# A change to a kernel

A Trainium2 kernel in Tile for eight cores. Each change is traced through the code before it is run; then its result is given, and at the end why.

## The reference

~~~python
import numpy as np
import jax
import jax.numpy as jnp
def _softmax(x, axis=-1):
    return jax.nn.softmax(x, axis=axis)
def _gelu(x):
    return jax.nn.gelu(x, approximate=True)
def _silu(x):
    return jax.nn.silu(x)
def _sigmoid(x):
    return jax.nn.sigmoid(x)
def _layernorm(x, axis=-1, eps=1e-05):
    m = jnp.mean(x, axis=axis, keepdims=True)
    v = jnp.var(x, axis=axis, keepdims=True)
    return (x - m) / jnp.sqrt(v + eps)
def _scatter_add(tgt, idx, src, axis=0):
    return tgt.at[idx].add(src)
def _segment_sum(src, seg, n):
    return jax.ops.segment_sum(src, seg, n)
kernel_name = 'mk_prb_d1_jaxref_r8_bd8a87'
def setup_float32(seed: int=0):
    np.random.seed(seed)
    _w = jnp.asarray
    def _L0_attn_setup():
        import jax, jax.numpy as jnp
        import numpy as np
        N_EMBD = 128
        BLOCK_SIZE = 256
        B = 8
        LN_EPS = 1e-05
        def _mlp(x, W1, b1, W2, b2):
            h = jax.nn.gelu(x @ W1 + b1, approximate=False)
            return h @ W2 + b2
        key = jax.random.key(0)
        ks = jax.random.split(key, 14)
        C = N_EMBD
        std = 0.02
        d = {'x': jax.random.normal(ks[0], (B, BLOCK_SIZE, C), dtype=jnp.float32)}
        names = ['q', 'k', 'v']
        i = 1
        for n in names:
            d[f'W1{n}'] = jax.random.normal(ks[i], (C, C), dtype=jnp.float32) * std
            i += 1
            d[f'b1{n}'] = jnp.zeros((C,), dtype=jnp.float32)
            d[f'W2{n}'] = jax.random.normal(ks[i], (C, C), dtype=jnp.float32) * std
            i += 1
            d[f'b2{n}'] = jnp.zeros((C,), dtype=jnp.float32)
        d['ln_w'] = jnp.ones((C,), dtype=jnp.float32)
        d['ln_b'] = jnp.zeros((C,), dtype=jnp.float32)
        return d
    _L0_attn_in = _L0_attn_setup()
    def _L0_ffn_setup():
        import jax, jax.numpy as jnp
        import numpy as np
        D = 128
        E = 12
        HS = 2 * D
        HR = 3 * D
        TAU = 1.5
        def _geglu(h):
            a, g = jnp.split(h, 2, axis=-1)
            return a * jax.nn.gelu(g, approximate=False)
        key = jax.random.key(0)
        ks = jax.random.split(key, 12)
        def xavier(k, shape):
            fan_in, fan_out = (shape[-2], shape[-1])
            lim = jnp.sqrt(6.0 / (fan_in + fan_out))
            return jax.random.uniform(k, shape, jnp.float32, -lim, lim)
        x = jax.random.normal(ks[0], (2, 128, D), jnp.float32)
        Ws1 = xavier(ks[1], (D, 2 * HS))
        bs1 = jnp.zeros((2 * HS,), jnp.float32)
        Ws2 = xavier(ks[2], (HS, D))
        bs2 = jnp.zeros((D,), jnp.float32)
        We1 = xavier(ks[3], (E, D, 2 * HR))
        be1 = jnp.zeros((E, 2 * HR), jnp.float32)
        We2 = xavier(ks[4], (E, HR, D))
        be2 = jnp.zeros((E, D), jnp.float32)
        Wr = xavier(ks[5], (D, E))
        br = jnp.zeros((E,), jnp.float32)
        return {'x': x, 'Ws1': Ws1, 'bs1': bs1, 'Ws2': Ws2, 'bs2': bs2, 'We1': We1, 'be1': be1, 'We2': We2, 'be2': be2, 'Wr': Wr, 'br': br}
    _L0_ffn_in = _L0_ffn_setup()
    _d = {'L0_attn_x': _L0_attn_in['x'], 'L0_attn_W1q': _L0_attn_in['W1q'], 'L0_attn_b1q': _L0_attn_in['b1q'], 'L0_attn_W2q': _L0_attn_in['W2q'], 'L0_attn_b2q': _L0_attn_in['b2q'], 'L0_attn_W1k': _L0_attn_in['W1k'], 'L0_attn_b1k': _L0_attn_in['b1k'], 'L0_attn_W2k': _L0_attn_in['W2k'], 'L0_attn_b2k': _L0_attn_in['b2k'], 'L0_attn_W1v': _L0_attn_in['W1v'], 'L0_attn_b1v': _L0_attn_in['b1v'], 'L0_attn_W2v': _L0_attn_in['W2v'], 'L0_attn_b2v': _L0_attn_in['b2v'], 'L0_attn_ln_w': _L0_attn_in['ln_w'], 'L0_attn_ln_b': _L0_attn_in['ln_b'], 'L0_ffn_Ws1': _L0_ffn_in['Ws1'], 'L0_ffn_bs1': _L0_ffn_in['bs1'], 'L0_ffn_Ws2': _L0_ffn_in['Ws2'], 'L0_ffn_bs2': _L0_ffn_in['bs2'], 'L0_ffn_We1': _L0_ffn_in['We1'], 'L0_ffn_be1': _L0_ffn_in['be1'], 'L0_ffn_We2': _L0_ffn_in['We2'], 'L0_ffn_be2': _L0_ffn_in['be2'], 'L0_ffn_Wr': _L0_ffn_in['Wr'], 'L0_ffn_br': _L0_ffn_in['br']}
    _x0 = _d['L0_attn_x']
    _d['L0_attn_x'] = jax.random.normal(jax.random.fold_in(jax.random.key(0), 1), (8, 512, 128), dtype=_x0.dtype)
    del _x0
    return _d
def reference_float32(L0_attn_x, L0_attn_W1q, L0_attn_b1q, L0_attn_W2q, L0_attn_b2q, L0_attn_W1k, L0_attn_b1k, L0_attn_W2k, L0_attn_b2k, L0_attn_W1v, L0_attn_b1v, L0_attn_W2v, L0_attn_b2v, L0_attn_ln_w, L0_attn_ln_b, L0_ffn_Ws1, L0_ffn_bs1, L0_ffn_Ws2, L0_ffn_bs2, L0_ffn_We1, L0_ffn_be1, L0_ffn_We2, L0_ffn_be2, L0_ffn_Wr, L0_ffn_br):
    def _L0_attn_ref(x, W1q, b1q, W2q, b2q, W1k, b1k, W2k, b2k, W1v, b1v, W2v, b2v, ln_w, ln_b):
        import jax, jax.numpy as jnp
        import numpy as np
        N_EMBD = 128
        BLOCK_SIZE = 256
        B = 8
        LN_EPS = 1e-05
        def _mlp(x, W1, b1, W2, b2):
            h = jax.nn.gelu(x @ W1 + b1, approximate=False)
            return h @ W2 + b2
        Bsz, T, C = x.shape
        q = _mlp(x, W1q, b1q, W2q, b2q)
        k = _mlp(x, W1k, b1k, W2k, b2k)
        v = _mlp(x, W1v, b1v, W2v, b2v)
        scale = np.sqrt(N_EMBD * BLOCK_SIZE).astype(np.float32)
        scores = jnp.einsum('bid,bjd->bij', q, k) / scale
        mask = jnp.tril(jnp.ones((T, T), dtype=scores.dtype))
        scores = scores * mask
        out = jnp.einsum('bij,bjd->bid', scores, v)
        mu = jnp.mean(out, axis=-1, keepdims=True)
        var = jnp.mean(jnp.square(out - mu), axis=-1, keepdims=True)
        out = (out - mu) * jax.lax.rsqrt(var + LN_EPS) * ln_w + ln_b
        return out
    def _L0_ffn_ref(x, Ws1, bs1, Ws2, bs2, We1, be1, We2, be2, Wr, br):
        import jax, jax.numpy as jnp
        import numpy as np
        D = 128
        E = 12
        HS = 2 * D
        HR = 3 * D
        TAU = 1.5
        def _geglu(h):
            a, g = jnp.split(h, 2, axis=-1)
            return a * jax.nn.gelu(g, approximate=False)
        B, T, Dm = x.shape
        xf = x.reshape(-1, Dm)
        ys = _geglu(xf @ Ws1 + bs1) @ Ws2 + bs2
        logits = (xf @ Wr + br) / TAU
        top_val, top_idx = jax.lax.top_k(logits, 2)
        top_w = jax.nn.softmax(top_val, axis=-1)
        onehot = jax.nn.one_hot(top_idx, E, dtype=x.dtype)
        w = jnp.einsum('nke,nk->ne', onehot, top_w)
        h = jnp.einsum('nd,edh->enh', xf, We1) + be1[:, None, :]
        act = _geglu(h)
        yE = jnp.einsum('enh,ehd->end', act, We2) + be2[:, None, :]
        yr = jnp.einsum('end,ne->nd', yE, w)
        return (ys + yr).reshape(B, T, Dm)
    x = L0_attn_x
    xn = _layernorm(x, axis=-1)
    x = x + _L0_attn_ref(xn, L0_attn_W1q, L0_attn_b1q, L0_attn_W2q, L0_attn_b2q, L0_attn_W1k, L0_attn_b1k, L0_attn_W2k, L0_attn_b2k, L0_attn_W1v, L0_attn_b1v, L0_attn_W2v, L0_attn_b2v, L0_attn_ln_w, L0_attn_ln_b) + _L0_ffn_ref(xn, L0_ffn_Ws1, L0_ffn_bs1, L0_ffn_Ws2, L0_ffn_bs2, L0_ffn_We1, L0_ffn_be1, L0_ffn_We2, L0_ffn_be2, L0_ffn_Wr, L0_ffn_br)
    return x
_drawn_inputs = setup_float32
def setup_float32(seed=0):
    import zlib
    import numpy as np
    out = dict(_drawn_inputs(seed))
    spreads = {'L0_attn_b1q': (0.0, 0.1),
     'L0_attn_b2q': (0.0, 0.1),
     'L0_attn_b1k': (0.0, 0.1),
     'L0_attn_b2k': (0.0, 0.1),
     'L0_attn_b1v': (0.0, 0.1),
     'L0_attn_b2v': (0.0, 0.1),
     'L0_attn_ln_w': (1.0, 0.2),
     'L0_attn_ln_b': (0.0, 0.1),
     'L0_ffn_bs1': (0.0, 0.1),
     'L0_ffn_bs2': (0.0, 0.1),
     'L0_ffn_be1': (0.0, 0.272),
     'L0_ffn_be2': (0.0, 0.1),
     'L0_ffn_br': (0.0, 0.1)}
    factors = {'L0_attn_W1v': 2.769}
    for name, (base, spread) in spreads.items():
        noise = np.random.default_rng([zlib.crc32(name.encode()), seed]).standard_normal(out[name].shape)
        drawn = base * np.exp(spread * noise) if base else spread * noise
        out[name] = jnp.asarray(drawn.astype(out[name].dtype))
    for name, factor in factors.items():
        out[name] = (out[name] * factor).astype(out[name].dtype)
    return out
def setup_inputs():
    return {k: jnp.asarray(v).astype(jnp.bfloat16) for k, v in setup_float32(0).items()}
def reference(**inputs):
    out = reference_float32(**{k: v.astype(jnp.float32) for k, v in inputs.items()})
    return jax.tree.map(lambda v: v.astype(jnp.bfloat16), out)
~~~

## The kernel

This version passes the check below. Parts that the changes do not touch are left out, as marked.

~~~python
import numpy as np
import concourse.bass as bass
import concourse.replica_groups as rg
from concourse import mybir
from concourse.ap import dram_disjoint_views
from concourse.libnrt import PhysicalAddress
BF = mybir.dt.bfloat16
F32 = mybir.dt.float32
AF = mybir.ActivationFunctionType
OP = mybir.AluOpType
ET = mybir.EngineType
E = 12
C = 128
TAU = 1.5
SCALE = float(1.0 / np.sqrt(np.float32(128 * 256)))
WIN = ((0, 64), (0, 96), (32, 128), (64, 128))
REACH = ((0, 1), (0, 1, 2), (1, 2, 3), (2, 3))
X = 32
def input_shard_spec():
    return {"L0_attn_x": (("core_a", "core_b", "hbm"), None, None)}
def _rank_phys(arm, r):
    return rg.logical_to_physical_core_id(arm.logical - arm.logical % 8 + r, arm.node_id_4)
def kernel(tc, ins, outs):
    nc = tc.nc
    out = outs[0]
    A = {k[len("L0_attn_"):]: v for k, v in ins.items() if k.startswith("L0_attn_")}
    Fn = {k[len("L0_ffn_"):]: v for k, v in ins.items() if k.startswith("L0_ffn_")}
    v, s, g, t_, sy = nc.vector, nc.scalar, nc.gpsimd, nc.tensor, nc.sync
# ... lines 29 to 33 left out
    ):
        def pt(name, tag=None, shape=(128, 512), dt=F32):
            return pp.tile(list(shape), dt, name=name, tag="bank", bufs=6)
        ordered = tc.manual_schedule(engines={ET.PE, ET.Activation, ET.DVE, ET.Pool, ET.SP})
        ordered.__enter__()
        x = cp.tile([128, 4, 128], BF, name="x")
        sy.dma_start(out=x[:].rearrange("p (u j) d -> p u j d", j=2), in_=A["x"][0].rearrange("(u p j) d -> p u j d", p=128, j=2))
        be1 = cp.tile([128, 768], BF, name="be1")
        rows = cp.tile([128, 128], BF, name="rows")
        brows = cp.tile([128, 128], BF, name="brows")
        onesb = cp.tile([128, 128], BF, name="onesb")
        mhalf = cp.tile([128, 4], F32, name="mhalf")
        nones = cp.tile([128, 128], BF, name="nones")
        P = wp.tile([128, 4, 6, 128, 2], BF, name="P")
        v.memset(onesb[:], 1.0)
        v.memset(mhalf[:], -0.5)
        v.memset(nones[:], -1.0)
        v.memset(rows[:], 0.0)
        v.memset(brows[:], 0.0)
        for t, (a, b) in enumerate(WIN):
            if a:
                v.memset(P[:, t, :, 0:a, :], 0.0)
            if b < 128:
                v.memset(P[:, t, :, b:128, :], 0.0)
        Px = wp.tile([128, 2, 128], BF, name="Px")
        ax = wp.tile([128, 3, 128], BF, name="ax")
        offs = cp.tile([128, 5, E], BF, name="offs")
        thr = cp.tile([128, 9], F32, name="thr")
        BD = cp.tile([128, 4, 128], BF, name="BD")
        wcat = cp.tile([128, 4, 32], BF, name="wcat")
        v.memset(wcat[:], 0.0)
        v.memset(wcat[:, 0, E:E + 2], 1.0)
        zero = onesb[:].unsqueeze(1)
        s.activation(out=be1[:].rearrange("p (a b) -> p a b", b=128), in_=zero.to_broadcast([128, 6, 128]), func=AF.Copy, scale=0.0)
        s.activation(out=BD[:], in_=zero.to_broadcast([128, 4, 128]), func=AF.Copy, scale=0.0)
        s.activation(out=ax[:], in_=zero.to_broadcast([128, 3, 128]), func=AF.Copy, scale=0.0)
        R = {n: k for k, n in enumerate(("b1v", "b1q", "b1k", "b2q", "b2k", "bs1"))}
        B = {"b2v": 0}
        def load_row(eng, n, src):
            k = src[:].shape[0] // 128
            tile, r = (rows, R[n]) if n in R else (brows, B[n])
            eng.dma_start(out=tile[r:r + k, :], in_=src[:].rearrange("(r p) -> r p", p=128))
        Wr = cp.tile([128, E], BF, name="Wr")
        br = cp.tile([128, E], BF, name="br")
        W = {n: cp.tile([128, 128], BF, name=n) for n in ("W1q", "W1k", "W1v", "W2q", "W2k", "W2v")}
        sy.dma_start(out=Wr[:], in_=Fn["Wr"][:, :])
        sy.dma_start(out=br[:], in_=Fn["br"][:].partition_broadcast(128))
        load_row(sy, "b1k", A["b1k"])
        load_row(sy, "bs1", Fn["bs1"])
        for n in ("W1q", "W1k", "W1v"):
            sy.dma_start(out=W[n][:], in_=A[n][:, :])
        for n in ("b2q", "b2k"):
            load_row(sy, n, A[n])
        for n in ("W2q", "W2k", "W2v"):
            sy.dma_start(out=W[n][:], in_=A[n][:, :])
        sy.dma_start(out=be1[0:E, :], in_=Fn["be1"][:, :])
        Ws1 = cp.tile([128, 2, 2, 128], BF, name="Ws1")
        sy.dma_start(out=Ws1[:], in_=Fn["Ws1"][:, :].rearrange("d (k j p) -> d k j p", k=2, j=2))
        W1 = cp.tile([128, E, 2, 128, 3], BF, name="W1")
        W2 = cp.tile([128, E, 3, 128], BF, name="W2")
        Ws2 = cp.tile([128, 2, 128], BF, name="Ws2")
        lnw = cp.tile([128, 128], BF, name="lnw")
        def load_w1(a, b):
            sy.dma_start(out=W1[:, a:b], in_=Fn["We1"][a:b].rearrange("e d (k p j) -> d e k p j", k=2, j=3))
        def load_w2(a, b):
            sy.dma_start(out=W2[:, a:b], in_=Fn["We2"][a:b].rearrange("e (p j) d -> p e j d", j=3))
        load_w1(0, 2)
        load_w2(0, 2)
        sy.dma_start(out=Ws2[:], in_=Fn["Ws2"][:, :].rearrange("(j p) d -> p j d", j=2))
        sy.dma_start(out=lnw[:], in_=A["ln_w"][:].partition_broadcast(128))
        load_w1(2, 4)
        load_w2(2, 5)
        load_w1(4, 7)
        load_w2(5, 9)
        load_w1(7, 10)
        load_w2(9, 12)
        load_w1(10, 12)
        for t in range(4):
            sy.dma_start(out=BD[32 * t:32 * t + E, t, :], in_=Fn["be2"][:, :])
        for k, src in enumerate((Fn["bs2"], A["ln_b"])):
            sy.dma_start(out=BD[E + k:E + k + 1, :, :], in_=src[:].rearrange("(o k d) -> o k d", o=1, k=1).to_broadcast([1, 4, 128]))
        W1x = cp.tile([128, 2, 128, 3], BF, name="W1x")
        W2x = cp.tile([128, 3, 128], BF, name="W2x")
        idx = wp.tile([128, 8], mybir.dt.uint32, name="idx")
        warm = cp.tile([128, 4], F32, name="warm")
        s.activation(out=warm[:], in_=mhalf[:], func=AF.Gelu)
        ident = cp.tile([128, 128], BF, name="ident")
        g.affine_select(out=ident[:], in_=onesb[:], pattern=[[-1, 128]], compare_op=OP.is_equal, fill=0.0, base=0, channel_multiplier=1)
        mle = cp.tile([128, 128], BF, name="mle")
        g.affine_select(out=mle[:], in_=onesb[:], pattern=[[1, 128]], compare_op=OP.is_ge, fill=0.0, base=0, channel_multiplier=-1)
        iotaT = cp.tile([128, 512], BF, name="iotaT")
        g.iota(iotaT[:], pattern=[[1, 512]], base=-256, channel_multiplier=0, allow_small_or_imprecise_dtypes=True)
        for n in ("b1v", "b1q"):
            load_row(g, n, A[n])
        own = cp.tile([128, 128], BF, name="own")
        v.scalar_tensor_tensor(out=own[:], in0=ident[:], scalar=129.0, in1=mle[:], op0=OP.mult, op1=OP.subtract)
        cen = cp.tile([128, 128], BF, name="cen")
        v.scalar_tensor_tensor(out=cen[:], in0=onesb[:], scalar=-1.0 / 128, in1=ident[:], op0=OP.mult, op1=OP.add)
        dummy = pt("dummy")
        def spin(n):
            for _ in range(n):
                t_.matmul(dummy[:], lhsT=onesb[:], rhs=nones[:].unsqueeze(1).to_broadcast([128, 4, 128]), start=True, stop=True)
        spin(4)
        smp = pt("smp")
        t_.matmul(smp[:, 0:E], lhsT=cen[:], rhs=Wr[:], start=True, stop=True)
        whl = wp.tile([128, 2, E], BF, name="whl")
        s.copy(out=whl[:, 0, :], in_=smp[:, 0:E])
        xTp = pt("xTp", shape=(128, 4, 128), dt=BF)
        for t in range(4):
            t_.transpose(xTp[:, t, :], x[:, t, :], ident[:])
        xT = wp.tile([128, 512], BF, name="xT")
        s.copy(out=xT[:], in_=xTp[:].rearrange("p t c -> p (t c)"))
        acc = [pp.tile([128, 2, 128], F32, name="acc%d" % u, tag="acc", bufs=2) for u in range(2)]
        for u in range(2):
            t_.matmul(acc[u][:], lhsT=ident[:], rhs=x[:, 2 * u:2 * u + 2, :], start=True, stop=False)
        spin(1)
        st1 = wp.tile([128, 4, 6], F32, name="st1")
        mv1 = wp.tile([128, 4, 2], F32, name="mv1")
        ve1 = wp.tile([128, 4], F32, name="ve1")
        rstd1 = wp.tile([128, 4], F32, name="rstd1")
        bve = wp.tile([128, 4, E], F32, name="bve")
        def stats_of(u):
# ... lines 156 to 160 left out
            v.tensor_scalar(out=ve1[:, hs], in0=mv1[:, hs, 1], scalar1=1e-5, scalar2=None, op0=OP.add)
            g.tensor_tensor(out=rstd1[:, hs], in0=ve1[:, hs], in1=mhalf[:, hs], op=OP.pow)
        def bve_of(u):
            hs = slice(2 * u, 2 * u + 2)
            v.tensor_tensor(out=bve[:, hs], in0=ve1[:, hs].unsqueeze(2).to_broadcast([128, 2, E]), in1=br[:].unsqueeze(1).to_broadcast([128, 2, E]), op=OP.mult)
        stats_of(0)
        v.tensor_tensor(out=whl[:, 1, :], in0=smp[:, 0:E], in1=whl[:, 0, :], op=OP.subtract)
# ... lines 168 to 174 left out
        cat = cp.tile([128, 4, E, 2], BF, name="cat")
        g.iota(cat[:, :, :, 0:1], pattern=[[128, 4], [0, E], [0, 1]], base=-256, channel_multiplier=1, allow_small_or_imprecise_dtypes=True)
        pcol = cp.tile([128, 1], F32, name="pcol")
# ... lines 178 to 184 left out
        cmpv = cp.tile([128, 2, 128, 2], BF, name="cmpv")
        def selr(n):
            return ident[:, B[n]:B[n] + 1].to_broadcast([128, 128])
        nmr1 = wp.tile([128, 4], F32, name="nmr1")
        brs = wp.tile([128, 4, E], F32, name="brs")
        z = wp.tile([128, 4, E], F32, name="z")
        m8 = wp.tile([128, 4, 8], F32, name="m8")
        top = wp.tile([128, 4, 2, E], BF, name="top")
        rk = wp.tile([128, 4, E], BF, name="rk")
        dn = wp.tile([128, 2, E], F32, name="dn")
        xn = wp.tile([128, 4, 128], BF, name="xn")
        xnT = wp.tile([128, 512], BF, name="xnT")
        xnTp = [pt("xnTp%d" % u, shape=(128, 2, 128), dt=BF) for u in range(2)]
        M = top[:, :, 1, :]
        def brs_of(u):
            hs = slice(2 * u, 2 * u + 2)
            v.tensor_tensor(out=brs[:, hs], in0=bve[:, hs], in1=rstd1[:, hs].unsqueeze(2).to_broadcast([128, 2, E]), op=OP.mult)
        def nmr_of(u):
            hs = slice(2 * u, 2 * u + 2)
            v.scalar_tensor_tensor(out=nmr1[:, hs], in0=mv1[:, hs, 0], scalar=-1.0, in1=rstd1[:, hs], op0=OP.mult, op1=OP.mult)
        def z_of(u):
            hs = slice(2 * u, 2 * u + 2)
            v.tensor_tensor(out=z[:, hs], in0=lgp[u][:], in1=brs[:, hs], op=OP.add)
        def max_of(u):
            for t in (2 * u, 2 * u + 1):
                v.max(out=m8[:, t, :], in_=z[:, t, :])
# ... lines 211 to 213 left out
        def xn_of(t):
            s.activation(out=xn[:, t, :], in_=x[:, t, :], func=AF.Identity, bias=nmr1[:, t:t + 1], scale=rstd1[:, t:t + 1])
        def xn_transpose(t):
            t_.transpose(xnTp[t // 2][:, t % 2, :], xn[:, t, :], ident[:])
        def xnT_evac(u):
            s.copy(out=xnT[:, 256 * u:256 * u + 256], in_=xnTp[u][:].rearrange("p t c -> p (t c)"))
# ... lines 220 to 268 left out
        s.copy(out=dn[:], in_=dnp[:])
# ... lines 270 to 274 left out
        dz = wp.tile([128, 4], F32, name="dz")
        g.tensor_tensor(out=dz[:], in0=m8[:, :, 0], in1=m8[:, :, 1], op=OP.subtract)
        dr = wp.tile([128, 4], F32, name="dr")
        g.tensor_tensor(out=dr[:], in0=dz[:], in1=rstd1[:], op=OP.mult)
        th = wp.tile([128, 4], F32, name="th")
# ... lines 280 to 282 left out
        bcol = wp.tile([128, 16], F32, name="bcol")
        s.copy(out=bcol[:], in_=btp[:])
        bep = pt("bep", shape=(128, 6, E), dt=BF)
# ... lines 286 to 289 left out
        becol = wp.tile([128, 6, E], F32, name="becol")
        bqs = wp.tile([128, 1], F32, name="bqs")
        g.tensor_scalar(out=bqs[:], in0=bcol[:, R["b2q"]:R["b2q"] + 1], scalar1=SCALE, scalar2=None, op0=OP.mult)
        w2 = wp.tile([128, 4], F32, name="w2")
        g.tensor_scalar(out=w2[:], in0=th[:], scalar1=-0.5, scalar2=0.5, op0=OP.mult, op1=OP.add)
        e1t = wp.tile([128, 4, E], F32, name="e1t")
        g.tensor_tensor(out=e1t[:], in0=top[:, :, 0, :], in1=th[:].unsqueeze(2).to_broadcast([128, 4, E]), op=OP.mult)
        mw = wp.tile([128, 4, E], F32, name="mw")
# ... lines 298 to 300 left out
        msk = cp.tile([128, 2, 2, 128], BF, name="msk")
# ... lines 302 to 304 left out
        def bc(n, k=0):
            return bcol[:, R[n] + k:R[n] + k + 1]
        hps, hT = {}, {}
        def hid(n):
            hps[n] = pt("h" + n)
            t_.matmul(hps[n][:], lhsT=W["W1" + n][:], rhs=xnT[:], start=True, stop=True)
        def hid_gelu(n):
            hT[n] = wp.tile([128, 512], BF, name="hT" + n)
            s.activation(out=hT[n][:], in_=hps[n][:], func=AF.Gelu, bias=bc("b1" + n))
        xg = wp.tile([128, E, C], BF, name="xg")
        xgp = {}
        def gather(ch, ts):
            if ch not in xgp:
                xgp[ch] = pt("xgp%d" % ch, shape=(128, 6, 32, 2))
            need = REACH[ch]
            for t in ts:
                t_.matmul(xgp[ch][:], lhsT=xn[:, t, :], rhs=P[:, t, :, 32 * ch:32 * ch + 32, :], start=t == need[0], stop=t == need[-1])
        def copy(eng, o, i):
            (eng.copy if eng is s else eng.tensor_copy)(out=o, in_=i)
        def gather_evac(ch, eng):
            copy(eng, xg[:, :, 32 * ch:32 * ch + 32].rearrange("p (g e) c -> p g c e", e=2), xgp[ch][:])
        wTb = {}
        wT = wp.tile([128, 128], BF, name="wT")
        def w_transpose():
            wTb[0] = pt("wTp", shape=(128, 128), dt=BF)
            t_.transpose(wTb[0][:], wcat[:].rearrange("p t e -> p (t e)"), ident[:])
        def w_evac(eng):
            copy(eng, wT[:], wTb[0][:])
        def acc_bias():
            for u in range(2):
                t_.matmul(acc[u][:], lhsT=wT[:], rhs=BD[:, 2 * u:2 * u + 2, :], start=False, stop=False)
        qT = wp.tile([128, 512], BF, name="qT")
        kT = wp.tile([128, 512], BF, name="kT")
        vv = wp.tile([128, 4, 128], BF, name="vv")
        qkv = {}
        def v_mm():
            vps = qkv["v"] = pt("vps")
            t_.matmul(vps[:], lhsT=selr("b2v"), rhs=brows[:].unsqueeze(1).to_broadcast([128, 4, 128]), start=True, stop=False)
            for t in range(4):
                t_.matmul(vps[:, t * 128:(t + 1) * 128], lhsT=hT["v"][:, t * 128:(t + 1) * 128], rhs=W["W2v"][:], start=False, stop=t == 3)
        def v_evac(eng):
            copy(eng, vv[:].rearrange("p t d -> p (t d)"), qkv["v"][:])
        def qk_mm(n):
            qkv[n] = pt(n + "ps")
            t_.matmul(qkv[n][:], lhsT=W["W2" + n][:], rhs=hT[n][:], start=True, stop=True)
        def q_evac(eng):
            if eng is s:
                s.activation(out=qT[:], in_=qkv["q"][:], func=AF.Identity, bias=bqs[:], scale=SCALE)
            else:
                v.tensor_scalar(out=qT[:], in0=qkv["q"][:], scalar1=SCALE, scalar2=bqs[:], op0=OP.mult, op1=OP.add)
        def k_evac(eng):
            if eng is s:
                s.activation(out=kT[:], in_=qkv["k"][:], func=AF.Identity, bias=bc("b2k"))
            else:
                v.tensor_scalar(out=kT[:], in0=qkv["k"][:], scalar1=bc("b2k"), scalar2=None, op0=OP.add)
        tkb = {}
        def slots(es):
            if not tkb:
                tkb[0] = pt("tkp", shape=(128, E, 2))
            tkp = tkb[0]
            for e in es:
                for t in range(4):
                    t_.matmul(tkp[:, e, :], lhsT=P[:, t, e // 2, :, e % 2], rhs=cat[:, t, e, :], start=t == 0, stop=t == 3)
        tk = wp.tile([128, E, 2], F32, name="tk")
        hg, ha, gg, ac, y, PT = {}, {}, {}, {}, {}, {}
        def Hg(e):
            hg[e] = pt("hg", shape=(128, 3, C))
            for j in range(3):
                t_.matmul(hg[e][:, j, :], lhsT=W1[:, e, 1, :, j], rhs=xg[:, e, :], start=True, stop=True)
        def Ha(e):
            ha[e] = pt("ha", shape=(128, 4, C))
            for j in range(3):
                t_.matmul(ha[e][:, j, :], lhsT=W1[:, e, 0, :, j], rhs=xg[:, e, :], start=True, stop=True)
        def G(e, j):
            if e not in gg:
                gg[e] = rp.tile([128, 3, C], BF, name="gg", bufs=4)
            s.activation(out=gg[e][:, j, :], in_=hg[e][:, j, :], func=AF.Gelu, bias=becol[:, 3 + j, e:e + 1])
        def Mu(e, j):
            if e not in ac:
                ac[e] = rp.tile([128, 3, C], BF, name="ac", bufs=4)
            v.scalar_tensor_tensor(out=ac[e][:, j, :], in0=ha[e][:, j, :], scalar=becol[:, j, e:e + 1], in1=gg[e][:, j, :], op0=OP.add, op1=OP.mult)
        def Y(e):
            yp = ha[e][:, 3, :]
            for j in range(3):
                t_.matmul(yp, lhsT=ac[e][:, j, :], rhs=W2[:, e, j, :], start=j == 0, stop=j == 2)
# ... lines 390 to 394 left out
        def Ye(e, eng):
            y[e] = wp.tile([128, 128], BF, name="y%d" % e)
            weigh(eng, y[e][:], ha[e][:, 3, :], tk[:, e, 1:2])
        def T(e, eng):
            PT[e] = wp.tile([128, 512], BF, name="PT%d" % e)
            eng.tensor_scalar(out=PT[e][:], in0=iotaT[:], scalar1=tk[:, e, 0:1], scalar2=None, op0=OP.is_equal)
        def Co(e, u, stop):
            for j in range(2):
                t = 2 * u + j
                t_.matmul(acc[u][:, j, :], lhsT=PT[e][:, t * 128:(t + 1) * 128], rhs=y[e][:], start=False, stop=stop and j == 1)
        ST, scp = {}, {}
        def score(j):
            n = 512 - 256 * (j // 2)
            scp[j] = pt("sc%d" % j)
            t_.matmul(scp[j][:, 0:n], lhsT=kT[:, j * 128:(j + 1) * 128], rhs=qT[:, 512 - n:], start=True, stop=True)
        def score_mask(j):
            ST[j] = wp.tile([128, 512 - 256 * (j // 2)], BF, name="ST%d" % j)
            v.tensor_tensor(out=ST[j][:, 0:256], in0=scp[j][:, 0:256], in1=msk[:, j % 2].rearrange("p a b -> p (a b)"), op=OP.mult)
        def score_rest(j, eng):
            copy(eng, ST[j][:, 256:512], scp[j][:, 256:512])
        st2 = wp.tile([128, 4, 6], F32, name="st2")
        mv2 = wp.tile([128, 4, 2], F32, name="mv2")
        ow = wp.tile([128, 4, 128], BF, name="ow")
        ve2 = wp.tile([128, 4], F32, name="ve2")
        on = wp.tile([128, 4, 128], BF, name="on")
        rstd2 = wp.tile([128, 4], F32, name="rstd2")
        nmr2 = wp.tile([128, 4], F32, name="nmr2")
        ops = {}
        def attend():
            ops[0] = pt("ops")
            for i in range(4):
                js = range(2) if i < 2 else range(4)
                for j in js:
                    o = (i - 2 * (j // 2)) * 128
                    t_.matmul(ops[0][:, i * 128:(i + 1) * 128], lhsT=ST[j][:, o:o + 128], rhs=vv[:, j, :], start=j == 0, stop=j == js[-1])
        def ln2_stats():
            for t in range(4):
                v.bn_stats(out=st2[:, t, :], in_=ops[0][:, t * 128:(t + 1) * 128])
            for t in range(4):
                v.bn_aggr(out=mv2[:, t, :], in_=st2[:, t, :])
            v.tensor_scalar(out=ve2[:], in0=mv2[:, :, 1], scalar1=1e-5, scalar2=None, op0=OP.add)
        def ln2_rstd():
            g.tensor_tensor(out=rstd2[:], in0=ve2[:], in1=mhalf[:], op=OP.pow)
            nmu = wp.tile([128, 4], F32, name="nmu")
            g.tensor_scalar(out=nmu[:], in0=mv2[:, :, 0], scalar1=-1.0, scalar2=None, op0=OP.mult)
            g.tensor_tensor(out=nmr2[:], in0=nmu[:], in1=rstd2[:], op=OP.mult)
        def ln2_norm(t, eng):
            if eng is v:
                v.tensor_scalar(out=on[:, t, :], in0=ops[0][:, t * 128:(t + 1) * 128], scalar1=rstd2[:, t:t + 1], scalar2=nmr2[:, t:t + 1], op0=OP.mult, op1=OP.add)
                return
            s.activation(out=on[:, t, :], in_=ops[0][:, t * 128:(t + 1) * 128], func=AF.Identity, bias=nmr2[:, t:t + 1], scale=rstd2[:, t:t + 1])
        def ln2_weigh():
            g.tensor_tensor(out=ow[:], in0=on[:], in1=lnw[:].unsqueeze(1).to_broadcast([128, 4, 128]), op=OP.mult)
        def ln2_add(u):
            t_.matmul(acc[u][:], lhsT=ident[:], rhs=ow[:, 2 * u:2 * u + 2], start=False, stop=False)
        xp = {}
        mm = wp.tile([128, 16], F32, name="mm")
        over = wp.tile([128, 9], F32, name="over")
        flag = wp.tile([128, 1], F32, name="flag")
        idxf = wp.tile([128, 1], F32, name="idxf")
        oh = wp.tile([128, E], BF, name="oh")
        eqx = wp.tile([128, 1], BF, name="eqx")
        moh = wp.tile([128, 2, E], BF, name="moh")
        zz = wp.tile([128, 2, 3, E], F32, name="zz")
        rw = wp.tile([128, 2, 3], BF, name="rw")
        xgx = wp.tile([128, X], BF, name="xgx")
        tkx = wp.tile([128, 2], F32, name="tkx")
        gx = wp.tile([128, 3, X], BF, name="gx")
        yx = wp.tile([128, 128], BF, name="yx")
        PTx = wp.tile([128, 512], BF, name="PTx")
        def fullest():
            v.max(out=mm[:, 0:8], in_=cnt[:, 4])
            v.max_index(out=idx[:], in_max=mm[:, 0:8], in_values=cnt[:, 4])
            v.max(out=mm[:, 8:16], in_=cnt[:, 0:4].rearrange("p a e -> p (a e)"))
            v.scalar_tensor_tensor(out=over[:], in0=mm[:, 0:9], scalar=1.0, in1=thr[:], op0=OP.mult, op1=OP.is_gt, accum_out=flag[:])
        def x_load():
            reg = nc.values_load(idx[0:1, 0:1], engines=[ET.SP], min_val=0, max_val=E - 1)
            sy.dma_start(out=W1x[:], in_=Fn["We1"][bass.ds(reg, 1)].rearrange("e d (k p j) -> d (e k) p j", k=2, j=3))
            sy.dma_start(out=W2x[:], in_=Fn["We2"][bass.ds(reg, 1)].rearrange("e (p j) d -> p (e j) d", j=3))
        def x_pick():
            g.memset(Px[:], 0.0)
            g.tensor_copy(out=idxf[:], in_=idx[:, 0:1])
            g.tensor_scalar(out=oh[:], in0=iotaT[:, 256:256 + E], scalar1=idxf[:], scalar2=None, op0=OP.is_equal)
            g.tensor_tensor(out=moh[:], in0=M[:, 2:4], in1=oh[:].unsqueeze(1).to_broadcast([128, 2, E]), op=OP.mult)
            g.tensor_scalar(out=eqx[:], in0=pcol[:], scalar1=idxf[:], scalar2=None, op0=OP.is_equal)
            for t in range(2):
                g.tensor_tensor(out=zz[:, t, 0:2], in0=cat[:, 2 + t].rearrange("p e k -> p k e"), in1=oh[:].unsqueeze(1).to_broadcast([128, 2, E]), op=OP.mult)
        def x_place():
            v.scalar_tensor_tensor(out=zz[:, :, 2], in0=dn[:], scalar=1.0, in1=moh[:], op0=OP.subtract, op1=OP.mult)
            with nc.allow_low_precision("one term of each sum is not 0"):
                v.tensor_reduce(out=rw[:], in_=zz[:], axis=mybir.AxisListType.X, op=OP.add)
            v.tensor_tensor(out=Px[:, :, 0:X], in0=iotaT[:, 256 - X:256].unsqueeze(1).to_broadcast([128, 2, X]), in1=rw[:, :, 2].unsqueeze(2).to_broadcast([128, 2, X]), op=OP.is_equal)
        def x_gather():
            b = xp["g"] = pt("xpg", shape=(128, X + 2))
            for t in range(2):
                t_.matmul(b[:, 0:X], lhsT=xn[:, 2 + t, :], rhs=Px[:, t, 0:X], start=t == 0, stop=t == 1)
            for t in range(2):
                t_.matmul(b[:, X:X + 2], lhsT=Px[:, t, :], rhs=rw[:, t, 0:2], start=t == 0, stop=t == 1)
        def x_evac(eng):
            copy(eng, xgx[:], xp["g"][:, 0:X])
            copy(eng, tkx[:], xp["g"][:, X:X + 2])
        def x_hid():
            b = xp["h"] = pt("xph", shape=(128, 6 * X + 128))
            for k in (1, 0):
                for j in range(3):
                    o = b[:, (3 * k + j) * X:(3 * k + j + 1) * X]
                    t_.matmul(o, lhsT=be1[:].rearrange("e (k p j) -> e k p j", k=2, j=3)[:, k, :, j], rhs=eqx[:].to_broadcast([128, X]), start=True, stop=False)
                    t_.matmul(o, lhsT=W1x[:, k, :, j], rhs=xgx[:], start=False, stop=True)
        def x_gelu():
            s.activation(out=gx[:].rearrange("p j c -> p (j c)"), in_=xp["h"][:, 3 * X:6 * X], func=AF.Gelu)
        def x_mul():
            v.tensor_tensor(out=ax[:, :, 0:X], in0=xp["h"][:, 0:3 * X].rearrange("p (j c) -> p j c", j=3), in1=gx[:], op=OP.mult)
        def x_out():
            o = xp["h"][:, 6 * X:]
            for j in range(3):
                t_.matmul(o, lhsT=ax[:, j, :], rhs=W2x[:, j, :], start=j == 0, stop=j == 2)
        def x_yevac(eng):
            weigh(eng, yx[:], xp["h"][:, 6 * X:], tkx[:, 1:2])
        def x_T(eng):
            eng.tensor_scalar(out=PTx[:], in0=iotaT[:], scalar1=tkx[:, 0:1], scalar2=None, op0=OP.is_equal)
        def x_co(u, stop):
            for j in range(2):
                t = 2 * u + j
                t_.matmul(acc[u][:, j, :], lhsT=PTx[:, t * 128:(t + 1) * 128], rhs=yx[:], start=False, stop=stop and j == 1)
        def spill(tail):
            fl = nc.values_load(flag[0:1, 0:1].bitcast(mybir.dt.int32), engines=[ET.PE, ET.Activation, ET.DVE], min_val=0, max_val=2 ** 31 - 1, skip_runtime_bounds_check_because="only compared with 0")
            with tc.If(fl > 0, preferred_fallthrough_block=False) as cmp:
                rest = wp.tile([128, 4, E], F32, name="rest")
                inx = wp.tile([128, 2, 2], F32, name="inx")
                for t, (a, b) in enumerate(WIN):
                    v.tensor_scalar(out=rest[:, t], in0=rk[:, t], scalar1=float(129 - b if t < 2 else a + 1), scalar2=None, op0=OP.is_lt)
                v.tensor_tensor(out=rest[:], in0=rest[:], in1=M, op=OP.mult)
                v.tensor_scalar(out=inx[:, 0], in0=rw[:, :, 2], scalar1=-0.5, scalar2=None, op0=OP.is_lt)
                v.tensor_scalar(out=inx[:, 1], in0=rw[:, :, 2], scalar1=-0.5 - X, scalar2=None, op0=OP.is_gt)
                v.tensor_tensor(out=inx[:, 0], in0=inx[:, 0], in1=inx[:, 1], op=OP.mult)
                ohx = wp.tile([128, 2, E], F32, name="ohx")
                v.tensor_tensor(out=ohx[:], in0=oh[:].unsqueeze(1).to_broadcast([128, 2, E]), in1=inx[:, 0].unsqueeze(2).to_broadcast([128, 2, E]), op=OP.mult)
                v.tensor_tensor(out=rest[:, 2:4], in0=rest[:, 2:4], in1=ohx[:], op=OP.subtract)
                v.tensor_tensor(out=rest[:], in0=rest[:], in1=cat[:, :, :, 1], op=OP.mult)
                fg = wp.tile([128, 512], BF, name="fg")
                fa = wp.tile([128, 3, 512], BF, name="fa")
                fy = wp.tile([128, 4, 128], BF, name="fy")
                for e in range(E):
                    for j in range(3):
                        pg, pa = pt("fpg"), pt("fpa")
                        t_.matmul(pg[:], lhsT=W1[:, e, 1, :, j], rhs=xnT[:], start=True, stop=True)
                        t_.matmul(pa[:], lhsT=W1[:, e, 0, :, j], rhs=xnT[:], start=True, stop=True)
                        s.activation(out=fg[:], in_=pg[:], func=AF.Gelu, bias=becol[:, 3 + j, e:e + 1])
                        v.scalar_tensor_tensor(out=fa[:, j], in0=pa[:], scalar=becol[:, j, e:e + 1], in1=fg[:], op0=OP.add, op1=OP.mult)
                    py = pt("fpy", shape=(128, 4, 128))
                    for t in range(4):
                        for j in range(3):
                            t_.matmul(py[:, t], lhsT=fa[:, j, t * 128:(t + 1) * 128], rhs=W2[:, e, j, :], start=j == 0, stop=j == 2)
                    v.tensor_tensor(out=fy[:], in0=py[:], in1=rest[:, :, e].unsqueeze(2).to_broadcast([128, 4, 128]), op=OP.mult)
                    for u in range(2):
                        t_.matmul(acc[u][:], lhsT=ident[:], rhs=fy[:, 2 * u:2 * u + 2], start=False, stop=False)
                tail()
            with cmp.Else():
                tail()
        shp, sa, sg = {}, {}, {}
        def sh(j, k):
            shp[j, k] = pt("sh%d%d" % (j, k))
            t_.matmul(shp[j, k][:], lhsT=Ws1[:, k, j, :], rhs=xnT[:], start=True, stop=True)
        def sh_gelu(j):
            sg[j] = wp.tile([128, 512], BF, name="sg%d" % j)
            s.activation(out=sg[j][:], in_=shp[j, 1][:], func=AF.Gelu, bias=bc("bs1", 2 + j))
        def sh_mul(j):
            sa[j] = wp.tile([128, 512], BF, name="sa%d" % j)
            v.scalar_tensor_tensor(out=sa[j][:], in0=shp[j, 0][:], scalar=bc("bs1", j), in1=sg[j][:], op0=OP.add, op1=OP.mult)
        def sh_add(j, u):
            for t in (2 * u, 2 * u + 1):
                t_.matmul(acc[u][:, t - 2 * u, :], lhsT=sa[j][:, t * 128:(t + 1) * 128], rhs=Ws2[:, j, :], start=False, stop=False)
        res = [wp.tile([128, 2, 128], BF, name="res%d" % u) for u in range(2)]
        fullest()
        x_load()
        hid("v")
        s.copy(out=becol[:], in_=bep[:])
        hid("q")
        hid_gelu("v")
        hid("k")
        sh(1, 1)
        sh(0, 0)
        hid_gelu("q")
        x_pick()
        v_mm()
        hid_gelu("k")
        w_transpose()
        gather(1, (0, 1))
        w_evac(v)
        sh_gelu(1)
        gather(1, (2,))
        slots(range(2))
        qk_mm("k")
        gather_evac(1, v)
        v_evac(s)
        slots(range(2, E))
        x_place()
        k_evac(s)
        sh(0, 1)
        v.tensor_copy(out=tk[:], in_=tkb[0][:])
        gather(0, (0, 1))
        T(3, v)
        sh_gelu(0)
        T(5, g)
        gather(3, (2,))
        T(8, v)
        gather(3, (3,))
        T(9, v)
        qk_mm("q")
        gather_evac(0, s)
        T(7, v)
        x_gather()
        gather_evac(3, v)
        sh(1, 0)
        q_evac(s)
        gather(2, (1,))
        sh_mul(0)
        gather(2, (2,))
        T(1, g)
        x_evac(s)
        gather(2, (3,))
        score(2)
        score(0)
        sh_mul(1)
        gather_evac(2, s)
        score(3)
        sh_add(0, 0)
        sh_add(0, 1)
        score(1)
        score_mask(3)
        Hg(1)
        x_T(g)
        score_mask(2)
        sh_add(1, 1)
        Ha(1)
        score_mask(1)
        G(1, 0)
        Hg(2)
        G(1, 1)
        sh_add(1, 0)
        score_mask(0)
        Hg(6)
        G(1, 2)
        Mu(1, 0)
        score_rest(1, s)
        score_rest(0, v)
        Ha(6)
        G(6, 0)
        T(4, g)
        Hg(0)
        Mu(1, 2)
        G(6, 1)
        Ha(0)
        Mu(6, 0)
        G(6, 2)
        Mu(6, 1)
        G(0, 0)
        attend()
        G(0, 1)
        Mu(6, 2)
        G(0, 2)
        Mu(0, 0)
        G(2, 0)
        Mu(0, 1)
        T(0, g)
        G(2, 1)
        Hg(9)
        Mu(0, 2)
        Y(6)
        G(2, 2)
        Mu(1, 1)
        G(9, 0)
        Y(0)
        ln2_stats()
        Ha(9)
        G(9, 1)
        Y(1)
        Ye(0, s)
        G(9, 2)
        acc_bias()
        T(10, g)
        Ye(1, s)
        x_hid()
        Ye(6, s)
        Hg(10)
        Mu(9, 1)
        Ha(10)
        x_gelu()
        Mu(9, 0)
        Co(0, 0, False)
        G(10, 0)
        Co(1, 1, False)
        Mu(9, 2)
        Hg(11)
        G(10, 1)
        Co(1, 0, False)
        x_mul()
        G(10, 2)
        ln2_rstd()
        Co(0, 1, False)
        Mu(10, 0)
        Y(9)
        G(11, 0)
        Mu(10, 1)
        x_out()
        G(11, 1)
        Hg(7)
        Ye(9, v)
        G(11, 2)
        x_yevac(v)
        G(7, 0)
        Ha(2)
        Mu(10, 2)
        Hg(4)
        G(7, 1)
        x_co(1, False)
        T(11, g)
        Mu(2, 1)
        G(7, 2)
        Y(10)
        Mu(2, 0)
        ln2_norm(0, s)
        Ha(11)
        x_co(0, False)
        Ye(10, v)
        Ha(4)
        G(4, 0)
        Mu(11, 0)
        Co(9, 1, False)
        G(4, 1)
        Co(9, 0, False)
        Mu(11, 2)
        Hg(8)
        G(4, 2)
        Co(10, 1, False)
        Mu(4, 0)
        ln2_norm(1, s)
        Co(10, 0, False)
        T(6, g)
        Mu(11, 1)
        Ha(8)
        G(8, 0)
        Mu(4, 2)
        G(8, 1)
        Y(11)
        Mu(2, 2)
        G(8, 2)
        Mu(8, 0)
        Ye(11, s)
        Y(2)
        Mu(8, 1)
        ln2_norm(2, s)
        Ha(7)
        Mu(8, 2)
        Co(11, 1, False)
        T(2, g)
        Ye(2, s)
        Hg(5)
        Mu(4, 1)
        Co(6, 1, False)
        ln2_norm(3, s)
        Mu(7, 1)
        Y(8)
        Y(4)
        G(5, 0)
        Mu(7, 0)
        Ha(5)
        G(5, 1)
        Ye(8, v)
        Co(6, 0, False)
        Co(11, 0, False)
        Ye(4, s)
        Mu(7, 2)
        Hg(3)
        G(5, 2)
        Mu(5, 0)
        Ha(3)
        ln2_weigh()
        Co(8, 0, False)
        Mu(5, 1)
        G(3, 0)
        Co(2, 0, False)
        Co(4, 1, False)
        G(3, 1)
        Mu(5, 2)
        Co(8, 1, False)
        Co(4, 0, False)
        G(3, 2)
        Mu(3, 0)
        Y(7)
        Mu(3, 1)
        Co(2, 1, False)
        Y(5)
        Mu(3, 2)
        Ye(7, s)
        ln2_add(1)
        ln2_add(0)
        Ye(5, v)
        Y(3)
        Co(7, 0, False)
        Co(5, 1, False)
        Ye(3, v)
        def tail():
            Co(5, 0, False)
            Co(7, 1, False)
            Co(3, 0, True)
            v.tensor_copy(out=res[0][:], in_=acc[0][:])
            Co(3, 1, True)
            s.copy(out=res[1][:], in_=acc[1][:])
        spill(tail)
        ordered.__exit__(None, None, None)
        every = [wp.tile([128, 8, 2, 128], BF, name="every%d" % u) for u in range(2)]
# ... lines 807 to 830 left out
~~~

## The check

Each version is built for the chip and then run in the instruction-level simulator with its race detector on. The run must end, and the outputs must be finite and agree with the reference within bounds. A version can fail by a data race, a semaphore race, a deadlock, NaN or inf, wrong values, a read of memory that it has not written, or a refusal by the build. The simulator fills memory that was never written with NaN and refuses most reads of bytes that still belong to an earlier tile. Tile gives a tile its slot at its first write; tiles of one tag take their slots in the order in which the code first writes them, while other ready work may be reordered; a deadlock over slots is found when the kernel is built. The race detector takes semaphore waits and drains, with what follows from them, as order. Queue order serves between TensorE's matmuls and transposes, except in the row-tile case below; on another engine it does not order a compute instruction's write after an earlier compute instruction's read, whatever the distance. It also counts as data races, when nothing orders them, two engines on one PSUM bank and 32-partition quadrant, reads included; two matmuls from different row tiles of one tiling mode into one bank and quadrant; and two Pool instructions in which different Q7 cores both read or both write the same 16 partitions, the cores being counted from each operand's start partition. A wait on an engine's compute instruction covers its earlier compute instructions. Most reads of SBUF or PSUM bytes last written under another tensor's name are refused, padding included.

## Change 1, to the kernel above

~~~diff
--- before.py
+++ after.py
@@ -64,9 +64,6 @@
         v.memset(wcat[:], 0.0)
         v.memset(wcat[:, 0, E:E + 2], 1.0)
         zero = onesb[:].unsqueeze(1)
-        s.activation(out=be1[:].rearrange("p (a b) -> p a b", b=128), in_=zero.to_broadcast([128, 6, 128]), func=AF.Copy, scale=0.0)
-        s.activation(out=BD[:], in_=zero.to_broadcast([128, 4, 128]), func=AF.Copy, scale=0.0)
-        s.activation(out=ax[:], in_=zero.to_broadcast([128, 3, 128]), func=AF.Copy, scale=0.0)
         R = {n: k for k, n in enumerate(("b1v", "b1q", "b1k", "b2q", "b2k", "bs1"))}
         B = {"b2v": 0}
         def load_row(eng, n, src):
@@ -117,6 +114,7 @@
         idx = wp.tile([128, 8], mybir.dt.uint32, name="idx")
         warm = cp.tile([128, 4], F32, name="warm")
         s.activation(out=warm[:], in_=mhalf[:], func=AF.Gelu)
+        s.activation(out=be1[:].rearrange("p (a b) -> p a b", b=128), in_=zero.to_broadcast([128, 6, 128]), func=AF.Copy, scale=0.0)
         ident = cp.tile([128, 128], BF, name="ident")
         g.affine_select(out=ident[:], in_=onesb[:], pattern=[[-1, 128]], compare_op=OP.is_equal, fill=0.0, base=0, channel_multiplier=1)
         mle = cp.tile([128, 128], BF, name="mle")
@@ -143,6 +141,8 @@
             t_.transpose(xTp[:, t, :], x[:, t, :], ident[:])
         xT = wp.tile([128, 512], BF, name="xT")
         s.copy(out=xT[:], in_=xTp[:].rearrange("p t c -> p (t c)"))
+        s.activation(out=BD[:], in_=zero.to_broadcast([128, 4, 128]), func=AF.Copy, scale=0.0)
+        s.activation(out=ax[:], in_=zero.to_broadcast([128, 3, 128]), func=AF.Copy, scale=0.0)
         acc = [pp.tile([128, 2, 128], F32, name="acc%d" % u, tag="acc", bufs=2) for u in range(2)]
         for u in range(2):
             t_.matmul(acc[u][:], lhsT=ident[:], rhs=x[:, 2 * u:2 * u + 2, :], start=True, stop=False)
@@ -565,241 +565,241 @@
             for t in (2 * u, 2 * u + 1):
                 t_.matmul(acc[u][:, t - 2 * u, :], lhsT=sa[j][:, t * 128:(t + 1) * 128], rhs=Ws2[:, j, :], start=False, stop=False)
         res = [wp.tile([128, 2, 128], BF, name="res%d" % u) for u in range(2)]
+        hid("q")
+        s.copy(out=becol[:], in_=bep[:])
+        hid("v")
+        hid_gelu("q")
+        gather(1, (0, 1))
+        gather(2, (1,))
+        hid_gelu("v")
+        sh(0, 1)
+        gather(3, (2,))
+        gather(2, (2,))
+        sh_gelu(0)
         fullest()
         x_load()
-        hid("v")
-        s.copy(out=becol[:], in_=bep[:])
-        hid("q")
-        hid_gelu("v")
+        w_transpose()
+        gather(3, (3,))
+        slots(range(2))
+        gather(2, (3,))
+        w_evac(v)
+        gather(1, (2,))
+        gather_evac(3, v)
+        x_pick()
+        sh(1, 1)
+        gather_evac(2, s)
         hid("k")
-        sh(1, 1)
+        gather_evac(1, v)
+        sh_gelu(1)
+        slots(range(2, E))
+        hid_gelu("k")
+        x_place()
+        qk_mm("q")
+        qk_mm("k")
+        v.tensor_copy(out=tk[:], in_=tkb[0][:])
+        T(6, v)
+        q_evac(s)
+        x_gather()
+        T(4, g)
+        T(1, v)
+        sh(1, 0)
+        T(2, v)
         sh(0, 0)
-        hid_gelu("q")
-        x_pick()
+        x_evac(s)
+        T(10, v)
+        gather(0, (0, 1))
+        k_evac(s)
+        sh_mul(0)
         v_mm()
-        hid_gelu("k")
-        w_transpose()
-        gather(1, (0, 1))
-        w_evac(v)
-        sh_gelu(1)
-        gather(1, (2,))
-        slots(range(2))
-        qk_mm("k")
-        gather_evac(1, v)
-        v_evac(s)
-        slots(range(2, E))
-        x_place()
-        k_evac(s)
-        sh(0, 1)
-        v.tensor_copy(out=tk[:], in_=tkb[0][:])
-        gather(0, (0, 1))
-        T(3, v)
-        sh_gelu(0)
-        T(5, g)
-        gather(3, (2,))
-        T(8, v)
-        gather(3, (3,))
-        T(9, v)
-        qk_mm("q")
         gather_evac(0, s)
-        T(7, v)
-        x_gather()
-        gather_evac(3, v)
-        sh(1, 0)
-        q_evac(s)
-        gather(2, (1,))
-        sh_mul(0)
-        gather(2, (2,))
-        T(1, g)
-        x_evac(s)
-        gather(2, (3,))
-        score(2)
+        T(11, g)
+        T(0, v)
         score(0)
         sh_mul(1)
-        gather_evac(2, s)
+        v_evac(s)
         score(3)
+        Hg(4)
+        Ha(4)
         sh_add(0, 0)
+        G(4, 0)
+        score_mask(3)
         sh_add(0, 1)
+        Hg(3)
+        G(4, 1)
+        score_mask(0)
+        Ha(3)
+        G(4, 2)
+        T(9, g)
+        sh_add(1, 1)
+        Mu(4, 0)
+        Hg(5)
+        G(3, 0)
+        sh_add(1, 0)
+        Mu(4, 2)
+        score_rest(0, s)
+        Ha(5)
+        Mu(3, 0)
+        G(5, 0)
         score(1)
-        score_mask(3)
+        Mu(4, 1)
+        G(5, 1)
+        Mu(5, 0)
+        G(5, 2)
+        Y(4)
+        G(3, 1)
+        Mu(5, 1)
+        T(3, g)
         Hg(1)
-        x_T(g)
-        score_mask(2)
-        sh_add(1, 1)
+        G(3, 2)
+        Mu(5, 2)
+        Ye(4, s)
+        Mu(3, 1)
         Ha(1)
+        G(1, 0)
         score_mask(1)
-        G(1, 0)
-        Hg(2)
+        Y(5)
         G(1, 1)
-        sh_add(1, 0)
-        score_mask(0)
-        Hg(6)
+        Hg(9)
+        Mu(3, 2)
         G(1, 2)
-        Mu(1, 0)
+        Co(4, 1, False)
+        Ye(5, v)
+        Co(4, 0, False)
         score_rest(1, s)
-        score_rest(0, v)
-        Ha(6)
-        G(6, 0)
-        T(4, g)
-        Hg(0)
-        Mu(1, 2)
-        G(6, 1)
-        Ha(0)
-        Mu(6, 0)
-        G(6, 2)
-        Mu(6, 1)
-        G(0, 0)
-        attend()
-        G(0, 1)
-        Mu(6, 2)
-        G(0, 2)
-        Mu(0, 0)
-        G(2, 0)
-        Mu(0, 1)
-        T(0, g)
-        G(2, 1)
-        Hg(9)
-        Mu(0, 2)
-        Y(6)
-        G(2, 2)
+        T(7, g)
+        Y(3)
         Mu(1, 1)
         G(9, 0)
+        Ha(9)
+        Mu(1, 0)
+        score(2)
+        G(9, 1)
+        Hg(7)
+        Mu(1, 2)
+        Ye(3, s)
+        score_mask(2)
+        G(9, 2)
+        Y(1)
+        G(7, 0)
+        Mu(9, 1)
+        Ha(7)
+        G(7, 1)
+        x_T(g)
+        Hg(10)
+        Mu(9, 2)
+        attend()
+        Ye(1, s)
+        Mu(7, 0)
+        G(7, 2)
+        Mu(7, 1)
+        G(10, 0)
+        Mu(9, 0)
+        G(10, 1)
+        Hg(2)
+        Mu(7, 2)
+        Ha(2)
+        G(10, 2)
+        ln2_stats()
+        Y(9)
+        G(2, 0)
+        T(8, g)
+        Y(7)
+        G(2, 1)
+        Hg(11)
+        G(2, 2)
+        Co(3, 0, False)
+        Co(1, 0, False)
+        Ye(7, s)
+        Co(3, 1, False)
+        Co(1, 1, False)
+        Ye(9, s)
+        Ha(11)
+        Mu(2, 0)
+        G(11, 0)
+        Co(7, 1, False)
+        Hg(0)
+        Mu(2, 2)
+        G(11, 1)
+        ln2_rstd()
+        Co(9, 0, False)
+        Ha(0)
+        Mu(11, 0)
+        G(11, 2)
+        Co(9, 1, False)
+        G(0, 0)
+        Mu(11, 1)
+        acc_bias()
+        G(0, 1)
+        Mu(2, 1)
+        Hg(8)
+        G(0, 2)
+        Co(7, 0, False)
+        Mu(0, 0)
+        Y(2)
+        G(8, 0)
+        Mu(0, 1)
+        Ha(8)
+        T(5, g)
+        G(8, 1)
+        Mu(0, 2)
+        G(8, 2)
+        Ye(2, v)
         Y(0)
-        ln2_stats()
-        Ha(9)
-        G(9, 1)
-        Y(1)
-        Ye(0, s)
-        G(9, 2)
-        acc_bias()
-        T(10, g)
-        Ye(1, s)
+        ln2_norm(0, s)
+        Mu(8, 1)
+        Hg(6)
+        Mu(8, 2)
+        ln2_norm(1, s)
+        Ha(6)
+        Ye(0, v)
+        Co(2, 0, False)
+        G(6, 0)
+        Co(2, 1, False)
+        Mu(11, 2)
+        G(6, 1)
+        Co(0, 1, False)
+        Mu(8, 0)
+        Co(5, 1, False)
+        G(6, 2)
+        Y(11)
+        Mu(6, 0)
+        ln2_norm(2, s)
+        Ha(10)
+        Mu(6, 1)
+        Y(8)
+        Ye(11, s)
+        Mu(6, 2)
         x_hid()
+        ln2_norm(3, s)
+        Mu(10, 0)
+        Co(5, 0, False)
+        Co(11, 1, False)
+        Ye(8, s)
+        Mu(10, 1)
+        Co(11, 0, False)
+        ln2_weigh()
+        Co(0, 0, False)
+        x_gelu()
+        Mu(10, 2)
+        Y(6)
+        Co(8, 0, False)
+        x_mul()
+        Co(8, 1, False)
         Ye(6, s)
-        Hg(10)
-        Mu(9, 1)
-        Ha(10)
-        x_gelu()
-        Mu(9, 0)
-        Co(0, 0, False)
-        G(10, 0)
-        Co(1, 1, False)
-        Mu(9, 2)
-        Hg(11)
-        G(10, 1)
-        Co(1, 0, False)
-        x_mul()
-        G(10, 2)
-        ln2_rstd()
-        Co(0, 1, False)
-        Mu(10, 0)
-        Y(9)
-        G(11, 0)
-        Mu(10, 1)
+        Y(10)
         x_out()
-        G(11, 1)
-        Hg(7)
-        Ye(9, v)
-        G(11, 2)
+        Co(6, 0, False)
+        Ye(10, s)
+        Co(6, 1, False)
         x_yevac(v)
-        G(7, 0)
-        Ha(2)
-        Mu(10, 2)
-        Hg(4)
-        G(7, 1)
-        x_co(1, False)
-        T(11, g)
-        Mu(2, 1)
-        G(7, 2)
-        Y(10)
-        Mu(2, 0)
-        ln2_norm(0, s)
-        Ha(11)
-        x_co(0, False)
-        Ye(10, v)
-        Ha(4)
-        G(4, 0)
-        Mu(11, 0)
-        Co(9, 1, False)
-        G(4, 1)
-        Co(9, 0, False)
-        Mu(11, 2)
-        Hg(8)
-        G(4, 2)
-        Co(10, 1, False)
-        Mu(4, 0)
-        ln2_norm(1, s)
-        Co(10, 0, False)
-        T(6, g)
-        Mu(11, 1)
-        Ha(8)
-        G(8, 0)
-        Mu(4, 2)
-        G(8, 1)
-        Y(11)
-        Mu(2, 2)
-        G(8, 2)
-        Mu(8, 0)
-        Ye(11, s)
-        Y(2)
-        Mu(8, 1)
-        ln2_norm(2, s)
-        Ha(7)
-        Mu(8, 2)
-        Co(11, 1, False)
-        T(2, g)
-        Ye(2, s)
-        Hg(5)
-        Mu(4, 1)
-        Co(6, 1, False)
-        ln2_norm(3, s)
-        Mu(7, 1)
-        Y(8)
-        Y(4)
-        G(5, 0)
-        Mu(7, 0)
-        Ha(5)
-        G(5, 1)
-        Ye(8, v)
-        Co(6, 0, False)
-        Co(11, 0, False)
-        Ye(4, s)
-        Mu(7, 2)
-        Hg(3)
-        G(5, 2)
-        Mu(5, 0)
-        Ha(3)
-        ln2_weigh()
-        Co(8, 0, False)
-        Mu(5, 1)
-        G(3, 0)
-        Co(2, 0, False)
-        Co(4, 1, False)
-        G(3, 1)
-        Mu(5, 2)
-        Co(8, 1, False)
-        Co(4, 0, False)
-        G(3, 2)
-        Mu(3, 0)
-        Y(7)
-        Mu(3, 1)
-        Co(2, 1, False)
-        Y(5)
-        Mu(3, 2)
-        Ye(7, s)
+        ln2_add(0)
         ln2_add(1)
-        ln2_add(0)
-        Ye(5, v)
-        Y(3)
-        Co(7, 0, False)
-        Co(5, 1, False)
-        Ye(3, v)
         def tail():
-            Co(5, 0, False)
-            Co(7, 1, False)
-            Co(3, 0, True)
+            Co(10, 0, False)
+            x_co(0, True)
             v.tensor_copy(out=res[0][:], in_=acc[0][:])
-            Co(3, 1, True)
+            x_co(1, False)
+            Co(10, 1, True)
             s.copy(out=res[1][:], in_=acc[1][:])
         spill(tail)
         ordered.__exit__(None, None, None)
~~~

### Trace

1. The diff, hunk by hunk.
   - Hunk 1 removes three ACT zero fills, of `be1` (128x768 BF), `BD` (128x4x128 BF) and `ax` (128x3x128 BF). They stood just after `zero = onesb[:].unsqueeze(1)`.
   - Hunk 2 re-inserts the `be1` fill after the `warm` Gelu.
   - Hunk 3 re-inserts the `BD` and `ax` fills after `s.copy(out=xT[:], ...)`.
   - Hunk 4 reorders the call list: hid, sh, gather, slots, score, Hg/Ha/G/Mu/Y/Ye/T/Co. It touches tag "bank" (6 slots), `gg` and `ac` (4 slots each), and `acc`. `fullest` and `x_load` come later, engines of some calls change, and the tail becomes Co(10) with x_co.

2. Hunk 2, the fill of `be1`. Its other writer is `sy.dma_start(out=be1[0:E, :], in_=Fn["be1"][:, :])`, in the load list after the W2 loads. In the old code the fill preceded that DMA, so rows 0..11 held the biases and rows 12..127 held 0. In the new code the program order is: DMA of rows 0..11, the remaining loads, `W1x`, `W2x`, `idx`, `warm`, then the fill. Does the fill spare rows 0..11? Its output is `be1[:].rearrange("p (a b) -> p a b", b=128)`, which is all 128 partitions and all 768 columns. Copy with scale 0.0 on ones gives 0. Tile follows program order for a write after a write, so the fill waits for the DMA and then overwrites it. `be1` is zero everywhere.

3. Who reads `be1` afterwards? `bep`, shape (128, 6, E) in BF, is written in lines left out and evacuated by `s.copy(out=becol[:], in_=bep[:])`. Its shape and the name `becol` point to transposes of `be1`, although those lines are not printed. A printed reader exists too: `x_hid` uses `lhsT=be1[:].rearrange(...)[:, k, :, j]` with `eqx`. That product becomes 0, so the extra tile of the fullest expert loses its hidden bias.

4. Hunk 3, the fill of `BD`. The DMAs are `sy.dma_start(out=BD[32 * t:32 * t + E, t, :], in_=Fn["be2"][:, :])` for t = 0..3, and two rows, BD[12:13] and BD[13:14], from `bs2` and `ln_b`. They all stand in the load section, before `W1x`. The fill now stands after the `xT` copy, about thirty lines later. It writes all of `BD[:]`. For t = 0, rows 0..11 of block 0 held be2 and become 0; for t = 3, rows 96..107 of block 3 become 0; rows 12 and 13 become 0 as well.

5. The reader is `acc_bias`: `t_.matmul(acc[u][:], lhsT=wT[:], rhs=BD[:, 2 * u:2 * u + 2, :], start=False, stop=False)`. With BD zero it adds 0 to both accumulators. No other printed line adds `be2`, `bs2` or `ln_b`. Their contribution to the output is gone.

6. Does the loss exceed rounding? The inputs set `L0_ffn_bs2` and `L0_attn_ln_b` to noise of spread 0.1, `be2` to 0.1 and `be1` to 0.272. The output adds ln_b and bs2 to every row directly, which gives a combined offset of about 0.14 standard deviation per column, and be2 weighted by the routing adds to it. Losing be1 shifts every routed hidden value. A bf16 rounding of values of order 1 is a few thousandths, so the error is tens of times larger.

7. The fill of `ax`: its only printed other writer is `x_mul`, far later, to columns 0:X. The fill still precedes it and precedes `x_out`, so columns 32..127 are zero when read. Nothing is lost here.

8. Could the moved fills make a cycle instead? ACT's fill of `be1` waits for a DMA on SP. The SP loads before it write constant tiles with `bufs` not in contention on printed lines, and no printed load waits on an ACT result after that point. `x_load` waits for `idx`, which comes from `fullest`, after all of these loads. So ACT waits only for data that arrives.

9. Hunk 4, tag "bank". Live tiles in program order: entering with `bep` and perhaps a PSUM `cnt` (its allocation is in lines left out). After gather(3, (2,)) the set is cnt, xgp1, xgp2, sh01, xgp3: five. After slots: xgp1, xgp2, xgp3, wTp, tkp: five. At score(1): ha4, hg3, ha3, hg5, ha5, sc1: six. At Hg(9): ha3, ha5, sc1, hg1, ha1, hg9: six. At attend: ha1, ha9, hg7, ha7, hg10, ops: six. At Ha(8): ops, ha2, ha11, ha0, hg8, ha8: six. At Ha(6): ops, ha11, ha0, ha8, hg6, ha6: six, then Ye(0) frees ha0. At x_hid: ops, ha8, ha6, ha10, xph: five. Seven is never reached, and each freeing reader precedes the next first write in the list.

10. `gg` and `ac`. At G(0,0) gg holds 10, 2, 11, 0: four. Mu(2,1) frees 2 before G(8,0), giving 10, 11, 0, 8. Mu(0,2) frees 0 before G(6,0), giving 10, 11, 8, 6. Mu(11,2) follows at once, ahead of any further G on a new expert. `ac` peaks at three, for example 2, 11, 0. Four slots suffice.

11. Completeness of the new list. Each expert has three G, three Mu before its Y, then Ye, then Co for both u; Mu(8,0) precedes Y(8), and Mu(11,2) precedes Y(11). All twelve T calls appear, each before its Co (T(5, g) before Co(5,1)). All four score masks, both rests and `v_evac` precede `attend`. `gather(2, ...)` runs t = 1, 2, 3, which matches start at 1 and stop at 3. `fullest` still precedes `x_load` and `x_pick`. The tail's last products close both accumulators with `x_co(0, True)` and `Co(10, 1, True)`.

12. Weighing. Steps 2 to 5 are certain on every schedule: the fills come after the loads they were meant to precede, and the dependency tracking enforces that damaging order rather than leaving it racy. All values stay finite, since zeros are written, and every byte read has been written. Slots and order show no other fault. The forecast is that the run ends and its outputs miss the reference because be1, be2, bs2 and ln_b have been erased.

Verdict before the run: it gives wrong values (chance of passing: 2 in 100).

### Result

The version gave wrong values.

~~~text
AssertionError: relative error 1.435616e-01 > 2e-2
assert 0.1435615933678486 < 0.02
~~~

## Trying a fix

Steps 2 to 5 of the trace found this fault: the relative error 0.1436 against 0.02 fits the erased `be1` and `BD`. Their biases must arrive after the zero fills; moving those loads behind the fills keeps the change's new fill positions.

~~~diff
--- before.py
+++ after.py
@@ -84,5 +84,4 @@
         for n in ("W2q", "W2k", "W2v"):
             sy.dma_start(out=W[n][:], in_=A[n][:, :])
-        sy.dma_start(out=be1[0:E, :], in_=Fn["be1"][:, :])
         Ws1 = cp.tile([128, 2, 2, 128], BF, name="Ws1")
         sy.dma_start(out=Ws1[:], in_=Fn["Ws1"][:, :].rearrange("d (k j p) -> d k j p", k=2, j=2))
@@ -106,8 +105,4 @@
         load_w2(9, 12)
         load_w1(10, 12)
-        for t in range(4):
-            sy.dma_start(out=BD[32 * t:32 * t + E, t, :], in_=Fn["be2"][:, :])
-        for k, src in enumerate((Fn["bs2"], A["ln_b"])):
-            sy.dma_start(out=BD[E + k:E + k + 1, :, :], in_=src[:].rearrange("(o k d) -> o k d", o=1, k=1).to_broadcast([1, 4, 128]))
         W1x = cp.tile([128, 2, 128, 3], BF, name="W1x")
         W2x = cp.tile([128, 3, 128], BF, name="W2x")
@@ -116,4 +111,5 @@
         s.activation(out=warm[:], in_=mhalf[:], func=AF.Gelu)
         s.activation(out=be1[:].rearrange("p (a b) -> p a b", b=128), in_=zero.to_broadcast([128, 6, 128]), func=AF.Copy, scale=0.0)
+        sy.dma_start(out=be1[0:E, :], in_=Fn["be1"][:, :])
         ident = cp.tile([128, 128], BF, name="ident")
         g.affine_select(out=ident[:], in_=onesb[:], pattern=[[-1, 128]], compare_op=OP.is_equal, fill=0.0, base=0, channel_multiplier=1)
@@ -143,4 +139,8 @@
         s.copy(out=xT[:], in_=xTp[:].rearrange("p t c -> p (t c)"))
         s.activation(out=BD[:], in_=zero.to_broadcast([128, 4, 128]), func=AF.Copy, scale=0.0)
+        for t in range(4):
+            sy.dma_start(out=BD[32 * t:32 * t + E, t, :], in_=Fn["be2"][:, :])
+        for k, src in enumerate((Fn["bs2"], A["ln_b"])):
+            sy.dma_start(out=BD[E + k:E + k + 1, :, :], in_=src[:].rearrange("(o k d) -> o k d", o=1, k=1).to_broadcast([1, 4, 128]))
         s.activation(out=ax[:], in_=zero.to_broadcast([128, 3, 128]), func=AF.Copy, scale=0.0)
         acc = [pp.tile([128, 2, 128], F32, name="acc%d" % u, tag="acc", bufs=2) for u in range(2)]
~~~

Each load now follows its zero fill in program order, so `x_hid` and `acc_bias` read the biases, as the likely transposes into `bep` also do. No tile, byte or slot is added. SP now waits for the two ACT fills, but their input is only `onesb`, which a memset writes, and no ACT work ahead of them needs a later load, so no cycle shows. The remaining risk is a second fault in the reordered list that the wrong values hid. Chance of passing: 87 in 100.

The patched version passed the check.

The pass confirms that the biases survive once `be1` and `BD` are loaded after their fills, and it brings out no fault in the reordered list; the patched version was not run on a chip. The patch cures the fault. The `BD` loads now cannot start before ACT's later fill, and the `be1` load stands behind the other weight loads and its own fill. The pass does not prove either move alone. The forecast's "likely transposes into `bep`" is a guess at left-out lines.

## Why change 1 failed

Of two writes to the same bytes of a tile, neither of them accumulating, the one later in program order decides what a following read finds, and, unless both are TensorE's, Tile's dependency tracking makes it wait for the earlier one. The rule comes from the language's dependency tracking and the code. Before the change, both full-tile fills stood right after `zero = onesb[:].unsqueeze(1)`, ahead of the loads, and that position protected the biases. The change put both fills behind the loads, so the fills zeroed the biases that the loads had written. A chip, which was not run, would lose the same biases.

The trace in hindsight. Steps 2, 4 and 5 decided it, and they hold. In step 9 the five tiles after slots hold: at the first `slots(range(2))`, `sh_gelu(0)` has freed `sh01`, and `fullest` has read `cnt`, if that is in PSUM under this tag as the step supposes. Step 8's "with `bufs` not in contention" rests on the pool's left-out lines. Step 3's `bep` reading rests on left-out lines, as does `cnt` in step 9. The patched version keeps the reordered call list and passes, which settles the doubts of steps 9 to 11 for the simulator.

To carry over. When a full-tile zero fill is moved past code that loads part of the same tile, check which write now comes last in program order: tracked order makes the later fill erase the load without any race being reported.
